# A change to a kernel

A Trainium2 kernel in raw Bass. Each change is traced through the code before it is run; then its result is given, and at the end why.

## The inputs

From the reference program:

~~~python
kernel_name = 'mk_seq_postln_d1_jaxref_r8_93a8d7'
~~~

The reference program's inputs, by name, type and shape:

~~~text
L0_attn_hidden_states: float32 [2, 512, 512]
L0_attn_Wq: float32 [512, 4096]
L0_attn_bq: float32 [4096]
L0_attn_Wk: float32 [512, 1024]
L0_attn_bk: float32 [1024]
L0_attn_Wv: float32 [512, 1024]
L0_attn_bv: float32 [1024]
L0_attn_Wo: float32 [4096, 512]
L0_attn_bo: float32 [512]
L0_ffn_W_base: float32 [512, 512]
L0_ffn_b_base: float32 [512]
L0_ffn_lora_A: float32 [16, 8, 512]
L0_ffn_lora_B: float32 [16, 512, 8]
L0_ffn_router_W: float32 [16, 512]
L0_ffn_router_b: float32 [16]
L0_ffn_domain_prior: float32 [16]
L0_ffn_active: int32 [4]
~~~

## The kernel

This version passes the check below. Parts that the changes do not touch are left out, as marked.

~~~python
import concourse.bass as bass
from concourse import mybir
from contextlib import ExitStack
F32 = mybir.dt.float32
F32R = mybir.dt.float32r
I32 = mybir.dt.int32
ALU = mybir.AluOpType
ACT = mybir.ActivationFunctionType
P = 128
B, S, HID = 2, 512, 512
H, G, D = 32, 8, 128
R = H // G
KT = HID // P
TT = S // P
NT = B * TT
STEPS = B * R
E, RANK = 16, 8
ER = E * RANK
ARW = 256
SCALE = float(D) ** -0.5
# ... lines 21 to 24 left out
OFF = -1.0e37
# ... lines 26 to 31 left out
ROPE_Q = [0, 2, 3, 4, 5, 7, 8, 9]
ROPE_K = {0: 1, 4: 6}
ROPE_PER = 10
# ... lines 35 to 43 stand in the diff
    return 1 if isinstance(g, int) and g < 0 and n == 4 else 0
def q_shift(g, n):
    return -1 if isinstance(g, int) and g == G - 1 and n == 5 else 0
def proj_q(g, n):
    return 4 + PROJ_PER * g + PROJ_Q[n] + q_shift(g, n)
# ... lines 49 to 54 left out
def proj_kv(g, n):
    return 4 + PROJ_PER * g + PROJ_KV[n] + kv_shift(g, n)
# ... lines 57 to 59 left out
    return 3 + ROPE_PER * g + ROPE_K[n] + kv_shift(g, n)
def rope_slot(j):
    return (3 + j) % 2
# ... lines 63 to 69 stand in the diff
    out_v = out.rearrange("b (t p) h -> p (b t) h", p=P)
    wq_v = wq.rearrange("(k p) n -> p k n", p=P)
    wk_v = wk.rearrange("(k p) n -> p k n", p=P)
    wv_v = wv.rearrange("(k p) n -> p k n", p=P)
    wo_v = wo.rearrange("(h d) n -> d h n", d=D)
    ctx = ExitStack()
    with ctx:
# ... lines 77 to 80 left out
        def sem(name):
            return ctx.enter_context(nc.semaphore(name))
        xT_hi = sb("xT_hi", [P, KT, B * S], F32R)
        xT_lo = sb("xT_lo", [P, KT, B * S], F32R)
        acc = sb("acc", [P, NT, HID])
        wq_raw = sb("wq_raw", [P, KT, R * D])
        wk_raw = sb("wk_raw", [P, KT, D])
        wv_raw = sb("wv_raw", [P, KT, D])
        wo_raw = sb("wo_raw", [P, R, HID])
        wq_hi = sb("wq_hi", [P, R, KT, D], F32R)
        wq_lo = sb("wq_lo", [P, R, KT, D], F32R)
        wkv_hi = sb("wkv_hi", [P, 2, KT, D], F32R)
        wkv_lo = sb("wkv_lo", [P, 2, KT, D], F32R)
        wo_hi = sb("wo_hi", [P, R, HID], F32R)
        wo_lo = sb("wo_lo", [P, R, HID], F32R)
        k_hi = sb("k_hi", [P, B, S], F32R)
# ... lines 97 to 109 left out
        cos_sb = sb("cos_sb", [P, S])
        sin_sb = sb("sin_sb", [P, S])
        mask_sb = sb("mask_sb", [P, S])
        ident = sb("ident", [P, P])
        bias_rows = sb("bias_rows", [H + 2 * G, D])
        bias_cols = sb("bias_cols", [P, H + 2 * G])
        row_bias = sb("row_bias", [P, HID])
# ... lines 117 to 119 left out
        rt_raw = sb("rt_raw", [E, HID])
        ids_sb = sb("ids_sb", [P, E])
        act_i = sb("act_i", [P, 4], I32)
        act_f = sb("act_f", [P, 4])
        cnt = sb("cnt", [P, 5, E])
        prior_sb = sb("prior_sb", [P, E])
        rb_sb = sb("rb_sb", [P, E])
        logit_c = sb("logit_c", [P, 4, E])
        neg_half = sb("neg_half", [P, TT])
# ... lines 129 to 132 left out
        sms = sb("sms", [P, 3, TT])
        wb_raw, la_raw, lb_raw = wq_raw, wk_raw, wv_raw
        wbT_hi = wq_hi[:].rearrange("p r k d -> p r (k d)")
        wbT_lo = wq_lo[:].rearrange("p r k d -> p r (k d)")
        ar_hi = wkv_hi[:].rearrange("p a k d -> p (a k d)").rearrange("p (k c) -> p k c", c=ARW)
        ar_lo = wkv_lo[:].rearrange("p a k d -> p (a k d)").rearrange("p (k c) -> p k c", c=ARW)
# ... lines 139 to 142 left out
        sm = rope_cos[:, 0, 0:4 * TT * E].rearrange("p (s t e) -> p s t e", s=4, t=TT)
        ps_proj = [ps("ps_proj0"), ps("ps_proj1")]
        ps_sc = [ps("ps_sc0"), ps("ps_sc1")]
# ... lines 146 to 156 stand in the diff
        zero_done, const_done = sem("zero_done"), sem("const_done")
        wq_hi_d, wq_lo_d = sem("wq_hi_d"), sem("wq_lo_d")
        wk_hi_d, wk_lo_d = sem("wk_hi_d"), sem("wk_lo_d")
        wv_hi_d, wv_lo_d = sem("wv_hi_d"), sem("wv_lo_d")
        wo_hi_d, wo_lo_d = sem("wo_hi_d"), sem("wo_lo_d")
        proj_done, evac_done = sem("proj_done"), sem("evac_done")
        cos_done, sin_done, rope_done = sem("cos_done"), sem("sin_done"), sem("rope_done")
        qk_hi_d, qk_lo_d = sem("qk_hi_d"), sem("qk_lo_d")
        sc_done, max_done, exp_done = sem("sc_done"), sem("max_done"), sem("exp_done")
        rinv_done, p_ready = sem("rinv_done"), sem("p_ready")
        tr_done, tr_hi_d, tr_lo_d = sem("tr_done"), sem("tr_hi_d"), sem("tr_lo_d")
        pv_done, ctx_hi_d, ctx_lo_d = sem("pv_done"), sem("ctx_hi_d"), sem("ctx_lo_d")
        wo_done, acc_done = sem("wo_done"), sem("acc_done")
        dve_chain, ln_done = sem("dve_chain"), sem("ln_done")
        stats_done, ve_done, rstd_done, x1b_done = sem("stats_done"), sem("ve_done"), sem("rstd_done"), sem("x1b_done")
        lb_sorted, pad_done, ln_prior, prior_eps = sem("lb_sorted"), sem("pad_done"), sem("ln_prior"), sem("prior_eps")
        z_done, nmx_done, e_done, zz_done = sem("z_done"), sem("nmx_done"), sem("e_done"), sem("zz_done")
        y_done, y_added, h2_done = sem("y_done"), sem("y_added"), sem("h2_done")
        prep_done, prep_hi_d, prep_lo_d = sem("prep_done"), sem("prep_hi_d"), sem("prep_lo_d")
        late_done, late_hi_d, late_lo_d = sem("late_done"), sem("late_hi_d"), sem("late_lo_d")
        def wait(eng, s, value):
            if isinstance(value, int) and value <= 0:
                return
            eng.wait_ge(s, value)
        def has(g):
# ... lines 182 to 187 stand in the diff
            return nc.tensor.matmul(out_ap, w_lo, m_hi, start=False, stop=last)
        def z_view(i):
            return ps_proj[(i % TT) // 2][:, (i % 2) * ARW:(i % 2 + 1) * ARW]
        def prep_view(k):
            full = ps_proj[k % 2][:]
            if k == PREP_RT:
                return full[:, 0:KT * E].rearrange("p (k c) -> p k c", k=KT)
            if k == PREP_A:
                return full.rearrange("p (k c) -> p k c", k=KT)
# ... lines 197 to 203 left out
        def preps(g, n, place):
            return {(6, 0): (0, 1), (6, 1): (2,), (7, 0): (3, 4), (7, 1): (5, 6)}.get((n, place), ()) if (
                isinstance(g, int) and g == G - 1) else ()
# ... lines 207 to 227 stand in the diff
            sp.dma_start(wb_raw[:], w_base.rearrange("(t p) h -> p t h", p=P)).then_inc(wb_in, 16)
            sp.wait_ge(wk_lo_d, G)
            sp.dma_start(la_raw[:].rearrange("p k d -> p (k d)"), lora_a.rearrange("e r h -> (e r) h")).then_inc(la_in, 16)
# ... lines 231 to 237 stand in the diff
                sp.dma_start(out_v[:, i, :], acc[:, i, :]).then_inc(out_done, 16)
# ... lines 239 to 264 stand in the diff
                if isinstance(proj, int):
                    wait(act, proj_done, proj + 1)
                else:
                    act.wait_ge(proj_done, projs_due)
                    act.reg_add(projs_due, projs_due, 1)
            def rotate(proj, rope, bank, slot, col):
                wait(act, rope_done, rope - 1)
                projected(proj)
                h = D // 2
                act.activation(rope_rot[0:h, slot, :], ps_proj[bank][h:D, :], ACT.Identity,
                               bias=bias_cols[h:D, bass.ds(col, 1)])
                act.activation(rope_rot[h:D, slot, :], ps_proj[bank][0:h, :], ACT.Identity,
                               bias=bias_cols[0:h, bass.ds(col, 1)]).then_inc(evac_done, 1)
            def prep_hi(k):
                wait(act, prep_done, k + 1)
                act.activation(prep_dst(k, wbT_hi, ar_hi, lbT_hi), prep_view(k), ACT.Copy).then_inc(prep_hi_d, 1)
            def step(g, n):
                prev, cur, nxt = has(g)
                if (cur if n else prev):
# ... lines 284 to 288 left out
                    act.activation(ctx_hi[:, b, h, :], ps_ctx[:], ACT.Copy).then_inc(ctx_hi_d, 1)
                if cur:
                    N, t = g * STEPS + n, tr_no(g, TR_P[n])
                    wait(act, pv_done, N)
                    wait(act, tr_done, t + 1)
                    act.activation(pT_hi[:, PT_T3:PT_T0], ps_tr[(1 + TR_P[n]) % 2][:], ACT.Copy).then_inc(tr_hi_d, 1)
                    wait(act, tr_done, t + 2)
                    act.activation(pT_hi[:, PT_T0:PT_T2], ps_tr[TR_P[n] % 2][:], ACT.Copy).then_inc(tr_hi_d, 1)
                has_q = cur if n < 6 else nxt
                if has_q:
# ... lines 299 to 304 stand in the diff
                    wait(act, tr_done, t + 3)
                    act.activation(pT_hi[:, PT_T2:PT_END], ps_tr[(1 + TR_P[n]) % 2][:, 0:256], ACT.Copy).then_inc(tr_hi_d, 1)
                has_s = cur if n < 7 else nxt
                slot = (n + 1) % 2
                def exps(i):
                    return act.activation(prob[:, slot, SCOL[i]:SCOL[i + 1]], prob[:, slot, SCOL[i]:SCOL[i + 1]],
                                          ACT.Exp, bias=negmax[:, slot, i:i + 1], scale=-1.0,
                                          accum_out=rowsum[:, slot, i:i + 1])
                V0 = (g * STEPS + n + 1) * SC_PER
                if has_s:
                    wait(act, max_done, V0 + 1)
                    exps(1)
                    exps(0)
                    wait(act, max_done, V0 + 2)
# ... lines 319 to 324 stand in the diff
                    col = g + H if n == 0 else g + (H + 1)
                    rotate(proj_kv(g, n), rope_k(g, n), bank_kv(g, n), rope_slot(ROPE_K[n] + kv_shift(g, n)), col)
                if n in (2, 6) and (cur if n == 2 else nxt):
                    wait(act, tr_done, (tr_no(g, TR_V[3]) if n == 6 else tr_no(g - 1, TR_V[7])) + 1)
                    projected(proj_kv(g, n))
                    col = g + (H + G) if n == 2 else g + (H + G + 1)
                    act.activation(vT[:], ps_proj[bank_kv(g, n)][:], ACT.Identity,
                                   bias=bias_cols[:, bass.ds(col, 1)]).then_inc(evac_done, 1)
                if (n == 1 and cur) or (n == 5 and nxt):
# ... lines 334 to 337 left out
                    act.activation(k_hi[:, b, :], rope_cos[:, sl, :], ACT.Copy).then_inc(qk_hi_d, 1)
                if has_q:
                    wait(act, rope_done, rope_q(g, n) + 1)
                    wait(act, sc_done, (g * STEPS + n + 1) * SC_PER)
                    act.activation(q_hi[:, n % 2, :], rope_cos[:, rope_slot(ROPE_Q[n] + q_shift(g, n)), :], ACT.Copy).then_inc(qk_hi_d, 1)
                if n in TR_V and (cur if n == 3 else nxt):
                    b = 1 if n == 3 else 0
                    wait(act, tr_done, tr_no(g, TR_V[n]) + 1)
                    wait(act, pv_done, g * STEPS + (0 if n == 3 else R))
                    act.activation(v_hi[:, b, :, :], ps_tr[(1 + TR_V[n]) % 2][:].rearrange("p (t d) -> p t d", t=TT),
                                   ACT.Copy).then_inc(tr_hi_d, 1)
                if cur and n == 3:
                    wait(act, wo_in, 16 * g + 16)
# ... lines 351 to 369 stand in the diff
            act.reg_mov(projs_due, proj_q(1, 0) + 1)
            with act.Fori(1, G - 1) as g:
                for n in range(STEPS):
                    step(g, n)
            for n in range(STEPS):
                step(G - 1, n)
            step(G, 0)
            def x1T_hi(i):
                act.wait_ge(late_done, i + 1)
                act.activation(xT_hi[:, :, i * P:(i + 1) * P], ps_tr[i % 2][:].rearrange("p (k t) -> p k t", k=KT),
                               ACT.Copy).then_inc(late_hi_d, 1)
            def zT_high(b):
                act.wait_ge(late_done, LATE_Z + b + 1)
                act.activation(zT_hi[:, b, :], ps_tr[b][:], ACT.Copy).then_inc(late_hi_d, 1)
            def router_exps(b):
                act.wait_ge(nmx_done, b + 1)
                for t in range(TT):
                    last = act.activation(sm[:, 1, t, :], sm[:, 0, t, :], ACT.Exp, bias=sms[:, 0, t:t + 1], scale=-1.0)
# ... lines 388 to 391 left out
            for i in range(TT, NT):
                x1T_hi(i)
            zT_high(0)
            router_exps(1)
# ... lines 396 to 406 stand in the diff
            def step(g, n):
                prev, cur, nxt = has(g)
                has_k = (n == 1 and cur) or (n == 5 and nxt)
                if has_k:
                    r = rope_k(g, n - 1)
                    sl = rope_slot(ROPE_K[n - 1] + kv_shift(g, n - 1))
                    sine(proj_kv(g, n - 1), r, sl)
                has_q = cur if n < 6 else nxt
                if has_q:
                    sine(proj_q(g, n), rope_q(g, n), rope_slot(ROPE_Q[n] + q_shift(g, n)))
                if has_k:
                    b = 1 if n == 1 else 0
                    wait(pool, qk_hi_d, r + 1)
                    low(k_lo[:, b, :], rope_cos[:, sl, :], k_hi[:, b, :]).then_inc(qk_lo_d, 1)
                if has_q:
                    wait(pool, qk_hi_d, rope_q(g, n) + 1)
                    low(q_lo[:, n % 2, :], rope_cos[:, rope_slot(ROPE_Q[n] + q_shift(g, n)), :],
                        q_hi[:, n % 2, :]).then_inc(qk_lo_d, 1)
                if cur and n == 3:
# ... lines 426 to 438 stand in the diff
                    pool.memset(ar_lo[:, :, ER + E:ARW].bitcast(F32), 0.0).then_inc(pad_done, 1)
                    pool.wait_ge(lb_in, 16)
                    pool.wait_ge(tr_done, tr_no(g, TR_V[3]) + 1)
# ... lines 442 to 458 stand in the diff
                for n in range(STEPS):
                    step(g, n)
            for n in range(STEPS):
                step(G - 1, n)
            pool.wait_ge(bb_in, 16)
            pool.wait_ge(const_done, 1)
            def rstd(c, dst, var):
                pool.wait_ge(ve_done, c + 1)
                pool.tensor_tensor(dst, var, neg_half[:, 0:var.shape[-1]], ALU.pow).then_inc(rstd_done, 1)
            for b in range(B):
                rstd(b, ln1_tmp[:, 1, :], ln1_tmp[:, 0, :])
                for i in range(b * TT, (b + 1) * TT):
                    pool.wait_ge(late_done, i + 1)
                    pool.tensor_tensor(acc[:, i, :], acc[:, i, :], row_bias[:], ALU.add).then_inc(x1b_done, 1)
            for i in range(NT):
                rstd(B + i, lnst[:, i % 2, 9:10], lnst[:, i % 2, 8:9])
        @block.vector
        def _(dve):
            chain = [0]
            def link(ins):
# ... lines 479 to 506 stand in the diff
                wait(dve, evac_done, proj + 1)
                nc.vector.scalar_tensor_tensor(rope_cos[:, slot, :], ps_proj[bank][:], bias_cols[:, bass.ds(col, 1)],
                                               cos_sb[:], ALU.add, ALU.mult).then_inc(cos_done, 1)
            def rope_part2(r, slot):
                wait(dve, cos_done, r + 1)
                wait(dve, sin_done, r + 1)
                nc.vector.tensor_tensor(rope_cos[:, slot, :], rope_cos[:, slot, :], rope_rot[:, slot, :],
                                        ALU.add).then_inc(rope_done, 1)
            def step(g, n):
                prev, cur, nxt = has(g)
                N = g * STEPS + n
                if (cur if n else prev):
                    m = (n - 1) % STEPS
                    wait(dve, ctx_hi_d, N)
                    low(ctx_lo[:, m // R, m % R, :], ps_ctx[:], ctx_hi[:, m // R, m % R, :]).then_inc(ctx_lo_d, 1)
                if cur:
                    t = tr_no(g, TR_P[n])
                    wait(dve, tr_hi_d, t + 1)
                    low(pT_lo[:, PT_T3:PT_T0], ps_tr[(1 + TR_P[n]) % 2][:], pT_hi[:, PT_T3:PT_T0]).then_inc(tr_lo_d, 1)
                    wait(dve, tr_hi_d, t + 2)
                    low(pT_lo[:, PT_T0:PT_T2], ps_tr[TR_P[n] % 2][:], pT_hi[:, PT_T0:PT_T2]).then_inc(tr_lo_d, 1)
                has_k = (n == 1 and cur) or (n == 5 and nxt)
                if has_k:
                    k_slot = rope_slot(ROPE_K[n - 1] + kv_shift(g, n - 1))
                    col = g + H if n == 1 else g + (H + 1)
                    rope_part1(proj_kv(g, n - 1), rope_k(g, n - 1), bank_kv(g, n - 1), k_slot, col)
                if (prev if n <= R else cur):
                    add_tile(g * STEPS + (n - R - 1), (n - R - 1) % STEPS)
                    if isinstance(g, int) and g * STEPS + (n - R - 1) >= STEPS * (G - 1):
# ... lines 536 to 539 left out
                has_s = cur if n < 7 else nxt
                def masked(i, bank, at):
                    w = (i + 1) * P
                    return nc.vector.tensor_tensor_reduce(
                        out=prob[:, slot, SCOL[i]:SCOL[i + 1]], in0=ps_sc[bank][:, at:at + w], in1=mask_sb[:, S - w:S],
                        scale=-SCALE, scalar=BIG, op0=ALU.add, op1=ALU.min, accum_out=negmax[:, slot, i:i + 1])
                def tile_ready(v):
                    if isinstance(g, int):
                        wait(dve, sc_done, (N + 1) * SC_PER + v + 1)
# ... lines 549 to 554 stand in the diff
                    masked(0, (n + 1) % 2, 256).then_inc(max_done, 1)
                    tile_ready(1)
                    masked(2, n % 2, 0).then_inc(max_done, 1)
                has_q = cur if n < 6 else nxt
                if has_q:
# ... lines 560 to 562 left out
                    rope_part1(proj_q(g, n), rope_q(g, n), bank_q(g, n), q_slot, col)
                for k in preps(g, n, 0):
                    prep_lo(k)
                if cur:
                    wait(dve, tr_hi_d, t + 3)
                    low(pT_lo[:, PT_T2:PT_END], ps_tr[(1 + TR_P[n]) % 2][:, 0:256], pT_hi[:, PT_T2:PT_END]).then_inc(tr_lo_d, 1)
# ... lines 569 to 573 left out
                if has_s:
                    for part, (i0, i1) in enumerate(((0, TT - 1), (TT - 1, TT))):
# ... lines 576 to 578 left out
                        for i in range(i0, i1):
                            last = nc.vector.tensor_scalar(prob[:, slot, SCOL[i]:SCOL[i + 1]],
                                                           prob[:, slot, SCOL[i]:SCOL[i + 1]],
                                                           rinv[:, slot, i:i + 1], None, ALU.mult)
# ... lines 583 to 588 stand in the diff
                    low(v_lo[:, b, :, :], ps_tr[(1 + TR_V[n]) % 2][:].rearrange("p (t d) -> p t d", t=TT),
                        v_hi[:, b, :, :]).then_inc(tr_lo_d, 1)
            def prep_lo(k):
                wait(dve, prep_hi_d, k + 1)
                low(prep_dst(k, wbT_lo, ar_lo, lbT_lo), prep_view(k), prep_dst(k, wbT_hi, ar_hi, lbT_hi)).then_inc(prep_lo_d, 1)
            def tile_stats(i):
                dve.wait_ge(acc_done, STEPS * (G - 1) + i + 1)
# ... lines 596 to 602 stand in the diff
                for n in range(STEPS):
                    step(g, n)
            dve.reg_mov(tiles_seen, (STEPS + 1) * SC_PER + 1)
            with dve.Fori(1, G - 1) as g:
                for n in range(STEPS):
                    step(g, n)
            for n in range(STEPS):
                step(G - 1, n)
            step(G, 0)
            def newton(v, y, tmp):
                link(nc.vector.tensor_tensor(tmp[0], v, y, ALU.mult))
                link(nc.vector.tensor_tensor(tmp[1], tmp[0], y, ALU.mult))
                link(nc.vector.tensor_scalar(tmp[2], tmp[1], -0.5, 1.5, ALU.mult, ALU.add))
                link(nc.vector.tensor_tensor(tmp[3], tmp[2], y, ALU.mult))
                return tmp[3]
            def first_norm(b):
# ... lines 619 to 621 left out
                link(last)
                nc.vector.tensor_scalar(ln1_tmp[:, 0, :], ln1_mv[:, :, 1], LN_EPS, None, ALU.add).then_inc(ve_done, 1)
# ... lines 624 to 626 left out
                for t in range(TT):
                    i = b * TT + t
                    nc.vector.tensor_scalar(acc[:, i, :], acc[:, i, :], ln1_mv[:, t, 0:1], r[:, t:t + 1],
                                            ALU.subtract, ALU.mult).then_inc(ln_done, 1)
            def x1T_low(i):
                cols = slice(i * P, (i + 1) * P)
                dve.wait_ge(late_hi_d, i + 1)
                low(xT_lo[:, :, cols], ps_tr[i % 2][:].rearrange("p (k t) -> p k t", k=KT), xT_hi[:, :, cols]).then_inc(late_lo_d, 1)
            def zT_low(b):
                dve.wait_ge(late_hi_d, LATE_Z + b + 1)
                low(zT_lo[:, b, :], ps_tr[b][:], zT_hi[:, b, :]).then_inc(late_lo_d, 1)
# ... lines 638 to 660 left out
            def finish_sum(i):
# ... lines 662 to 664 left out
                nc.vector.tensor_tensor(acc[:, i, :], acc[:, i, :], ps_y[i % TT][:], ALU.add).then_inc(y_added, 1)
# ... lines 666 to 668 left out
                nc.vector.tensor_scalar(st[:, 8:9], st[:, 7:8], LN_EPS, None, ALU.add).then_inc(ve_done, 1)
            def finish_norm(i):
                st = lnst[:, i % 2, :]
                dve.wait_ge(rstd_done, B + i + 1)
                dve.wait_ge(ve_done, B + i + 1)
                r = newton(st[:, 8:9], st[:, 9:10], [st[:, j:j + 1] for j in range(10, 14)])
                nc.vector.tensor_scalar(acc[:, i, :], acc[:, i, :], st[:, 6:7], r, ALU.subtract, ALU.mult).then_inc(h2_done, 1)
            def add_late(t):
                add_tile(STEPS * G - R + t, TT + t, ps_y[t])
# ... lines 678 to 689 left out
            for i in range(TT, NT):
# ... lines 691 to 697 left out
            for i in range(2, NT):
                finish_sum(i)
                finish_norm(i - 1)
            finish_norm(NT - 1)
# ... lines 702 to 716 stand in the diff
                    last = three(ps_proj[bank][:], w_hi[:, k, :], w_lo[:, k, :], xT_hi[:, k, cols], xT_lo[:, k, cols],
                                 k == 0, k == KT - 1)
                last.then_inc(proj_done, 1)
            def tr_free(g, j):
                wait(pe, tr_lo_d, tr_no(g, j) - 1)
# ... lines 722 to 724 left out
            def step(g, n):
                prev, cur, nxt = has(g)
                slot = n % 2
                def p_tile(t, i, at, bank):
                    c = SCOL[i] + t * P
                    return nc.tensor.transpose(ps_tr[bank][:, at:at + P], prob[:, slot, c:c + P], ident[:])
                if cur:
# ... lines 732 to 737 left out
                    last.then_inc(tr_done, 1)
# ... lines 739 to 741 left out
                    last.then_inc(tr_done, 1)
                if cur if n < 6 else nxt:
                    m = (n + 2) % STEPS
                    b, h = m // R, m % R
                    proj_bank_free(g, PROJ_Q[n] + q_shift(g, n), proj_q(g, n))
# ... lines 747 to 752 stand in the diff
                    tr_free(g, j + 2)
                    for i in range(2, TT):
                        last = p_tile(2, i, (i - 2) * P, (1 + j) % 2)
                    last.then_inc(tr_done, 1)
                has_s = cur if n < 7 else nxt
                m = (n + 1) % STEPS
                V0 = (g * STEPS + (n + 1)) * SC_PER
                def scores(i, bank, at):
                    w = max(P * (i + 1), 256)
                    q = slice(i * P, (i + 1) * P)
# ... lines 763 to 768 stand in the diff
                    scores(0, m % 2, 256).then_inc(sc_done, 1)
                    wait(pe, max_done, V0)
                    scores(2, (m + 1) % 2, 0).then_inc(sc_done, 1)
                for k in preps(g, n, 1):
# ... lines 773 to 782 stand in the diff
                if has_out:
                    out_heads(g, n, 0, ahead)
                if has_s:
                    wait(pe, max_done, V0 + 1)
                    scores(3, m % 2, 0).then_inc(sc_done, 1)
                if has_out:
                    out_heads(g, n, ahead, R)
                if n in TR_V and (cur if n == 3 else nxt):
                    wait(pe, evac_done, proj_kv(g, n - 1) + 1)
                    tr_free(g, TR_V[n])
                    for t in range(TT):
                        last = nc.tensor.transpose(ps_tr[(1 + TR_V[n]) % 2][:, t * P:(t + 1) * P], vT[:, t * P:(t + 1) * P], ident[:])
                    last.then_inc(tr_done, 1)
                if cur:
                    N, b = g * STEPS + n, n // R
                    wait(pe, ctx_lo_d, N)
                    wait(pe, tr_lo_d, tr_no(g, TR_P[n]) + 3)
                    for t, s0, c in ((0, 0, PT_T0), (1, 128, PT_T1), (2, 256, PT_T2), (3, 256, PT_ZERO)):
                        w = S - s0
                        last = three(ps_ctx[:, s0:S], v_hi[:, b, t, :], v_lo[:, b, t, :], pT_hi[:, c:c + w], pT_lo[:, c:c + w],
                                     t == 0, t == TT - 1)
                    last.then_inc(pv_done, 1)
            def out_heads(g, n, h0, h1, bank=None):
# ... lines 806 to 809 left out
                for h in range(h0, h1):
# ... lines 811 to 814 left out
                    c = slice(t * P, (t + 1) * P)
                    last = three((bank or ps_out)[:], ctx_hi[:, b, h, c], ctx_lo[:, b, h, c], wo_hi[:, h, :], wo_lo[:, h, :],
# ... lines 817 to 819 left out
            def prep(k):
# ... lines 821 to 825 left out
                if k < KT:
                    wait(pe, wb_in, 16)
                    for t in range(HID // P):
                        last = nc.tensor.transpose(bank[:, t * P:(t + 1) * P], wb_raw[:, t, k * P:(k + 1) * P], ident[:])
                elif k == PREP_A:
                    wait(pe, la_in, 16)
                    for k2 in range(KT):
                        last = nc.tensor.transpose(bank[:, k2 * P:(k2 + 1) * P], la_raw[:, k2, :], ident[:])
                elif k == PREP_RT:
                    wait(pe, rt_in, 16)
                    for k2 in range(KT):
                        last = nc.tensor.transpose(bank[:, k2 * E:(k2 + 1) * E], rt_raw[:, k2 * P:(k2 + 1) * P], ident[0:E, 0:E])
                else:
                    wait(pe, lb_sorted, 1)
                    for j in range(4):
                        last = nc.tensor.transpose(bank[:, j * P:(j + 1) * P], lb_jer[:, j * ER:(j + 1) * ER], ident[:])
# ... lines 842 to 848 stand in the diff
            with pe.Fori(1, G - 1) as g:
                for n in range(STEPS):
                    step(g, n)
            for n in range(STEPS):
                step(G - 1, n)
            def x1_transpose(i):
                wait(pe, ln_done, i + 1)
                if i < 2:
                    wait(pe, tr_lo_d, TR_ALL)
                wait(pe, late_lo_d, i - 1)
                for k in range(KT):
                    last = nc.tensor.transpose(ps_tr[i % 2][:, k * P:(k + 1) * P], acc[:, i, k * P:(k + 1) * P], ident[:])
                last.then_inc(late_done, 1)
            def out_late(t):
                if t == 0:
                    wait(pe, max_done, STEPS * G * SC_PER)
                if t == 2:
                    wait(pe, acc_done, STEPS * G - R)
                if t == 3:
                    wait(pe, ctx_lo_d, STEPS * G)
                out_heads(G, t, 0, R, ps_y[t])
# ... lines 870 to 880 left out
            def dense(i):
                if i < TT:
                    wait(pe, acc_done, STEPS * G - R + i + 1)
# ... lines 884 to 929 left out
def _shape_constants():
    import numpy as np
    half = D // 2
# ... lines 933 to 954 left out
~~~

## The check

Each version is built for the chip and then run in the instruction-level simulator with its race detector on. The run must end, and the outputs must be finite and agree with the reference within bounds. A version can fail by a data race, a semaphore race, a deadlock, NaN or inf, wrong values, a read of memory that it has not written, or a refusal by the build. The simulator fills memory that was never written with NaN and refuses most reads of bytes that still belong to an earlier tile.

## Change 1, to the kernel above

~~~diff
--- before.py
+++ after.py
@@ -35,9 +35,8 @@
 TR_P = [0, 3, 6, 9, 13, 16, 19, 22]
 TR_V = {3: 12, 7: 25}
 TR_PER = 26
-TR_X = NT
 SC_PER = 3
-TR_ALL = TR_X + 1 + TR_PER * (G - 1) + 25
+TR_ALL = 1 + TR_PER * (G - 1) + 25
 PREP_A, PREP_RT, PREP_LB, N_PREP = 4, 5, 6, 7
 LATE_Z = NT
 def kv_shift(g, n):
@@ -63,7 +62,7 @@
 PROJ_ALL = proj_q(G - 1, 5) + 1
 ROPE_ALL = rope_q(G - 1, 5) + 1
 def tr_no(g, j):
-    return TR_X + 1 + TR_PER * g + j
+    return 1 + TR_PER * g + j
 def layer_program(nc, x, wq, bq, wk, bk, wv, bv, wo, bo, w_base, b_base, lora_a, lora_b,
                   router_w, router_b, prior, active, cos_t, sin_t, ident_t, mask_t, ids_t, out):
     x_v = x.rearrange("b (t p) h -> p (b t) h", p=P)
@@ -146,11 +145,13 @@
         ps_tr = [ps("ps_tr0"), ps("ps_tr1")]
         ps_ctx = ps("ps_ctx")
         ps_out = ps("ps_out")
+        ps_x = [*ps_tr, *ps_sc, ps_ctx, ps_out, *ps_tr]
         ps_y = [ps_sc[0], ps_sc[1], ps_out, ps_ctx]
-        x_in = [sem("x_in0"), sem("x_in1")]
+        x_in = [sem(f"x_in{i}") for i in range(TT)] + [sem("x_in_b1")]
+        x_tr, x_hi_d, x_lo_d = sem("x_tr"), sem("x_hi_d"), sem("x_lo_d")
         ident_in, bias_in, rope_in, mask_in = sem("ident_in"), sem("bias_in"), sem("rope_in"), sem("mask_in")
-        bo_in, small_in = sem("bo_in"), sem("small_in")
-        wq_in, wk_in, wv_in, wo_in = sem("wq_in"), sem("wk_in"), sem("wv_in"), sem("wo_in")
+        bo_in, prior_in, small_in = sem("bo_in"), sem("prior_in"), sem("small_in")
+        wq_in, wk_in, wv_in, wo_in = [sem("wq_in0"), sem("wq_in1")], sem("wk_in"), sem("wv_in"), sem("wo_in")
         wb_in, la_in, lb_in, rt_in, bb_in = sem("wb_in"), sem("la_in"), sem("lb_in"), sem("rt_in"), sem("bb_in")
         out_done = sem("out_done")
         bias_tr, bias_done, acc_init = sem("bias_tr"), sem("bias_done"), sem("acc_init")
@@ -182,6 +183,8 @@
             if not isinstance(g, int):
                 return True, True, True
             return 1 <= g <= G, 0 <= g < G, g < G - 1
+        def first(g):
+            return isinstance(g, int) and g < 0
         def three(out_ap, w_hi, w_lo, m_hi, m_lo, first, last):
             nc.tensor.matmul(out_ap, w_hi, m_hi, start=first, stop=False)
             nc.tensor.matmul(out_ap, w_hi, m_lo, start=False, stop=False)
@@ -207,21 +210,38 @@
         block = ctx.enter_context(nc.Block())
         @block.sync
         def _(sp):
-            for b in range(B):
-                sp.dma_start(acc[:, b * TT:(b + 1) * TT, :], x_v[:, b * TT:(b + 1) * TT, :]).then_inc(x_in[b], 16)
-                if b == 0:
-                    sp.dma_start(wk_raw[:], wk_v[:, :, 0:D]).then_inc(wk_in, 16)
-                    sp.dma_start(wq_raw[:], wq_v[:, :, 0:R * D]).then_inc(wq_in, 16)
-                    sp.dma_start(wv_raw[:], wv_v[:, :, 0:D]).then_inc(wv_in, 16)
+            half = R * D // 2
+            def wq_half(i, start):
+                sp.dma_start(wq_raw[:, :, i * half:(i + 1) * half], wq_v[:, :, start]).then_inc(wq_in[i], 16)
+            sp.dma_start(ident[:], ident_t).then_inc(ident_in, 16)
+            sp.dma_start(prior_sb[:], prior.partition_broadcast(P)).then_inc(prior_in, 16)
+            for i in range(TT):
+                sp.dma_start(acc[:, i, :], x_v[:, i, :]).then_inc(x_in[i], 16)
+            sp.dma_start(wk_raw[:], wk_v[:, :, 0:D]).then_inc(wk_in, 16)
+            sp.dma_start(bias_rows[0:H, :], bq.rearrange("(h d) -> h d", d=D)).then_inc(bias_in, 16)
+            sp.dma_start(bias_rows[H:H + G, :], bk.rearrange("(h d) -> h d", d=D)).then_inc(bias_in, 16)
+            sp.dma_start(bias_rows[H + G:H + 2 * G, :], bv.rearrange("(h d) -> h d", d=D)).then_inc(bias_in, 16)
+            wq_half(0, slice(0, half))
+            sp.dma_start(cos_sb[:], cos_t).then_inc(rope_in, 16)
+            sp.dma_start(sin_sb[:], sin_t).then_inc(rope_in, 16)
+            sp.dma_start(wv_raw[:], wv_v[:, :, 0:D]).then_inc(wv_in, 16)
+            sp.dma_start(acc[:, TT:NT, :], x_v[:, TT:NT, :]).then_inc(x_in[TT], 16)
             sp.dma_start(mask_sb[:], mask_t).then_inc(mask_in, 16)
+            wq_half(1, slice(half, 2 * half))
+            sp.dma_start(row_bias[:], bo.partition_broadcast(P)).then_inc(bo_in, 16)
             sp.dma_start(wo_raw[:], wo_v[:, 0:R, :]).then_inc(wo_in, 16)
+            sp.dma_start(rb_sb[:], router_b.partition_broadcast(P)).then_inc(small_in, 16)
+            sp.dma_start(act_i[:], active.partition_broadcast(P)).then_inc(small_in, 16)
+            sp.dma_start(ids_sb[:], ids_t).then_inc(small_in, 16)
+            sp.dma_start(rt_raw[:], router_w).then_inc(rt_in, 16)
             with sp.Fori(1, G) as g:
                 sp.wait_ge(wk_lo_d, g)
                 sp.dma_start(wk_raw[:], wk_v[:, :, bass.ds(g * D, D)]).then_inc(wk_in, 16)
                 sp.wait_ge(wv_lo_d, g)
                 sp.dma_start(wv_raw[:], wv_v[:, :, bass.ds(g * D, D)]).then_inc(wv_in, 16)
                 sp.wait_ge(wq_lo_d, g * R)
-                sp.dma_start(wq_raw[:], wq_v[:, :, bass.ds(g * (R * D), R * D)]).then_inc(wq_in, 16)
+                wq_half(0, bass.ds(g * (R * D), half))
+                wq_half(1, bass.ds(g * (R * D) + half, half))
                 sp.wait_ge(wo_lo_d, g * R)
                 sp.dma_start(wo_raw[:], wo_v[:, bass.ds(g * R, R), :]).then_inc(wo_in, 16)
             sp.wait_ge(wq_lo_d, G * R)
@@ -231,7 +251,7 @@
             sp.wait_ge(wv_lo_d, G)
             sp.dma_start(lb_raw[:].rearrange("p k d -> p (k d)").rearrange("p (e c) -> p e c", e=E),
                          lora_b.rearrange("e (p j) r -> p e (j r)", j=4)).then_inc(lb_in, 16)
-            sp.wait_ge(acc_init, 1)
+            sp.wait_ge(acc_init, NT)
             sp.dma_start(row_bias[:], b_base.partition_broadcast(P)).then_inc(bb_in, 16)
             for i in range(NT):
                 sp.wait_ge(h2_done, i + 1)
@@ -239,26 +259,33 @@
             sp.wait_ge(out_done, 16 * NT)
         @block.scalar
         def _(act):
-            act.dma_start(ident[:], ident_t).then_inc(ident_in, 16)
-            act.dma_start(bias_rows[0:H, :], bq.rearrange("(h d) -> h d", d=D)).then_inc(bias_in, 16)
-            act.dma_start(bias_rows[H:H + G, :], bk.rearrange("(h d) -> h d", d=D)).then_inc(bias_in, 16)
-            act.dma_start(bias_rows[H + G:H + 2 * G, :], bv.rearrange("(h d) -> h d", d=D)).then_inc(bias_in, 16)
-            act.dma_start(cos_sb[:], cos_t).then_inc(rope_in, 16)
-            act.dma_start(sin_sb[:], sin_t).then_inc(rope_in, 16)
-            act.dma_start(prior_sb[:], prior.partition_broadcast(P)).then_inc(small_in, 16)
-            act.dma_start(rb_sb[:], router_b.partition_broadcast(P)).then_inc(small_in, 16)
-            act.dma_start(act_i[:], active.partition_broadcast(P)).then_inc(small_in, 16)
-            act.dma_start(ids_sb[:], ids_t).then_inc(small_in, 16)
-            act.dma_start(row_bias[:], bo.partition_broadcast(P)).then_inc(bo_in, 16)
-            act.dma_start(rt_raw[:], router_w).then_inc(rt_in, 16)
             act.wait_ge(prior_eps, 1)
             act.activation(logit_c[:, 1, :], logit_c[:, 0, :], ACT.Ln).then_inc(ln_prior, 1)
+            act.wait_ge(const_done, 1)
+            act.activation(sms[:, 0, :], neg_half[:], ACT.Exp)
+            def x_high(i):
+                act.wait_ge(x_tr, i + 1)
+                act.activation(xT_hi[:, :, i * P:(i + 1) * P], ps_x[i][:].rearrange("p (k t) -> p k t", k=KT),
+                               ACT.Copy).then_inc(x_hi_d, 1)
+            def wq_high(g, h):
+                wait(act, wq_in[h // 2], 16 * g + 16)
+                act.activation(wq_hi[:, h, :, :], wq_raw[:, :, h * D:(h + 1) * D], ACT.Copy).then_inc(wq_hi_d, 1)
+            def wk_high(g):
+                wait(act, wk_in, 16 * g + 16)
+                act.activation(wkv_hi[:, 0, :, :], wk_raw[:], ACT.Copy).then_inc(wk_hi_d, 1)
+            def wv_high(g):
+                wait(act, wv_in, 16 * g + 16)
+                act.activation(wkv_hi[:, 1, :, :], wv_raw[:], ACT.Copy).then_inc(wv_hi_d, 1)
+            x_high(0)
+            x_high(1)
+            wk_high(0)
+            x_high(2)
+            x_high(3)
             act.wait_ge(bias_tr, 1)
             act.activation(bias_cols[:], ps_out[:, 0:H + 2 * G], ACT.Copy).then_inc(bias_done, 1)
-            for i in range(NT):
-                act.wait_ge(tr_done, i + 1)
-                act.activation(xT_hi[:, :, i * P:(i + 1) * P], ps_tr[i % 2][:].rearrange("p (k t) -> p k t", k=KT),
-                               ACT.Copy).then_inc(tr_hi_d, 1)
+            wq_high(0, 0)
+            wv_high(0)
+            wq_high(0, 1)
             act.wait_ge(bias_done, 1)
             projs_due = act.alloc_register("projs_due")
             def projected(proj):
@@ -299,6 +326,12 @@
                     m = (n + 2) % STEPS
                     col = g * R + m % R if n < 6 else g * R + (R + m % R)
                     rotate(proj_q(g, n), rope_q(g, n), bank_q(g, n), rope_slot(ROPE_Q[n] + q_shift(g, n)), col)
+                if first(g) and n == 6:
+                    x_high(TT)
+                    x_high(TT + 1)
+                if first(g) and n == 7:
+                    wq_high(0, 2)
+                    wq_high(0, 3)
                 for k in preps(g, n, 0):
                     prep_hi(k)
                 if cur:
@@ -319,6 +352,9 @@
                     exps(2).then_inc(exp_done, 1)
                     wait(act, max_done, V0 + 3)
                     exps(3).then_inc(exp_done, 1)
+                if first(g) and n == 7:
+                    x_high(TT + 2)
+                    x_high(TT + 3)
                 for k in preps(g, n, 1):
                     prep_hi(k)
                 if n in (0, 4) and (cur if n == 0 else nxt):
@@ -351,19 +387,17 @@
                     wait(act, wo_done, STEPS * g)
                     for h in range(R):
                         act.activation(wo_hi[:, h, :], wo_raw[:, h, :], ACT.Copy).then_inc(wo_hi_d, 1)
-                if nxt and n == 2:
-                    wait(act, wk_in, 16 * g + 32)
-                    wait(act, proj_done, proj_kv(g, 0) + 1)
-                    act.activation(wkv_hi[:, 0, :, :], wk_raw[:], ACT.Copy).then_inc(wk_hi_d, 1)
-                if nxt and 4 <= n <= 5:
-                    wait(act, wq_in, 16 * g + 32)
-                    for h in (2 * (n - 4), 2 * (n - 4) + 1):
-                        wait(act, proj_done, proj_q(g, h + 2) + 1)
-                        act.activation(wq_hi[:, h, :, :], wq_raw[:, :, h * D:(h + 1) * D], ACT.Copy).then_inc(wq_hi_d, 1)
-                if nxt and n == 4:
-                    wait(act, wv_in, 16 * g + 32)
-                    wait(act, proj_done, proj_kv(g, 2) + 1)
-                    act.activation(wkv_hi[:, 1, :, :], wv_raw[:], ACT.Copy).then_inc(wv_hi_d, 1)
+                if nxt and not first(g):
+                    if n == 2:
+                        wait(act, proj_done, proj_kv(g, 0) + 1)
+                        wk_high(g + 1)
+                    if n in (4, 5):
+                        for h in (2 * (n - 4), 2 * (n - 4) + 1):
+                            wait(act, proj_done, proj_q(g, h + 2) + 1)
+                            wq_high(g + 1, h)
+                    if n == 4:
+                        wait(act, proj_done, proj_kv(g, 2) + 1)
+                        wv_high(g + 1)
             for g in (-1, 0):
                 for n in range(STEPS):
                     step(g, n)
@@ -396,11 +430,20 @@
             zT_high(1)
         @block.gpsimd
         def _(pool):
+            pool.memset(neg_half[:], -0.5).then_inc(const_done, 1)
             pool.memset(pT_hi[:, PT_ZERO:PT_T3].bitcast(F32), 0.0)
             pool.memset(pT_lo[:, PT_ZERO:PT_T3].bitcast(F32), 0.0).then_inc(zero_done, 1)
-            pool.memset(neg_half[:], -0.5).then_inc(const_done, 1)
             def low(dst, full, high):
                 return pool.tensor_tensor(dst, full, high.bitcast(F32), ALU.subtract)
+            def wq_low(g, h):
+                wait(pool, wq_hi_d, g * R + h + 1)
+                low(wq_lo[:, h, :, :], wq_raw[:, :, h * D:(h + 1) * D], wq_hi[:, h, :, :]).then_inc(wq_lo_d, 1)
+            def wk_low(g):
+                wait(pool, wk_hi_d, g + 1)
+                low(wkv_lo[:, 0, :, :], wk_raw[:], wkv_hi[:, 0, :, :]).then_inc(wk_lo_d, 1)
+            def wv_low(g):
+                wait(pool, wv_hi_d, g + 1)
+                low(wkv_lo[:, 1, :, :], wv_raw[:], wkv_hi[:, 1, :, :]).then_inc(wv_lo_d, 1)
             def sine(proj, r, slot):
                 wait(pool, evac_done, proj + 1)
                 pool.tensor_tensor(rope_rot[:, slot, :], rope_rot[:, slot, :], sin_sb[:], ALU.mult).then_inc(sin_done, 1)
@@ -426,13 +469,23 @@
                     for h in range(R):
                         wait(pool, wo_hi_d, g * R + h + 1)
                         low(wo_lo[:, h, :], wo_raw[:, h, :], wo_hi[:, h, :]).then_inc(wo_lo_d, 1)
-                if nxt and n == 2:
-                    wait(pool, wk_hi_d, g + 2)
-                    low(wkv_lo[:, 0, :, :], wk_raw[:], wkv_hi[:, 0, :, :]).then_inc(wk_lo_d, 1)
-                if nxt and 4 <= n <= 5:
-                    for h in (2 * (n - 4), 2 * (n - 4) + 1):
-                        wait(pool, wq_hi_d, g * R + (R + h + 1))
-                        low(wq_lo[:, h, :, :], wq_raw[:, :, h * D:(h + 1) * D], wq_hi[:, h, :, :]).then_inc(wq_lo_d, 1)
+                if nxt and not first(g):
+                    if n == 2:
+                        wk_low(g + 1)
+                    if n in (4, 5):
+                        wq_low(g + 1, 2 * (n - 4))
+                        wq_low(g + 1, 2 * (n - 4) + 1)
+                    if n == 4:
+                        wv_low(g + 1)
+                if first(g) and n == 7:
+                    wq_low(0, 2)
+                    wq_low(0, 3)
+                if isinstance(g, int) and g == 0 and n < TT:
+                    if n == 0:
+                        pool.wait_ge(bo_in, 16)
+                        pool.wait_ge(x_tr, NT)
+                    for i in (2 * n, 2 * n + 1):
+                        pool.tensor_tensor(acc[:, i, :], acc[:, i, :], row_bias[:], ALU.add).then_inc(acc_init, 1)
                 if isinstance(g, int) and g == G - 1 and n == 5:
                     pool.wait_ge(proj_done, proj_kv(g, 2) + 1)
                     pool.memset(ar_hi[:, :, ER + E:ARW].bitcast(F32), 0.0)
@@ -442,17 +495,13 @@
                     pool.tensor_copy(lb_jer[:].rearrange("p (j e r) -> p e j r", j=4, e=E),
                                      lb_raw[:].rearrange("p k d -> p (k d)").rearrange("p (e j r) -> p e j r", e=E, j=4)
                                      ).then_inc(lb_sorted, 1)
-                if nxt and n == 4:
-                    wait(pool, wv_hi_d, g + 2)
-                    low(wkv_lo[:, 1, :, :], wv_raw[:], wkv_hi[:, 1, :, :]).then_inc(wv_lo_d, 1)
+            wk_low(0)
+            wq_low(0, 0)
+            wv_low(0)
+            wq_low(0, 1)
             pool.wait_ge(rope_in, 32)
             for n in range(STEPS):
                 step(-1, n)
-            pool.wait_ge(bo_in, 16)
-            pool.wait_ge(tr_done, NT)
-            for i in range(NT):
-                last = pool.tensor_tensor(acc[:, i, :], acc[:, i, :], row_bias[:], ALU.add)
-            last.then_inc(acc_init, 1)
             for n in range(STEPS):
                 step(0, n)
             with pool.Fori(1, G - 1) as g:
@@ -479,28 +528,29 @@
                 chain[0] += 1
                 ins.then_inc(dve_chain, 1)
                 dve.wait_ge(dve_chain, chain[0])
-            dve.wait_ge(small_in, 64)
+            dve.wait_ge(prior_in, 16)
             nc.vector.tensor_scalar(logit_c[:, 0, :], prior_sb[:], PRIOR_EPS, None, ALU.add).then_inc(prior_eps, 1)
-            link(nc.vector.tensor_copy(act_f[:], act_i[:]))
-            link(nc.vector.tensor_scalar(cnt[:, 0, :], ids_sb[:], act_f[:, 0:1], None, ALU.is_equal))
-            for a in range(1, 4):
-                link(nc.vector.scalar_tensor_tensor(cnt[:, a, :], ids_sb[:], act_f[:, a:a + 1], cnt[:, a - 1, :],
-                                                    ALU.is_equal, ALU.add))
-            link(nc.vector.tensor_scalar(cnt[:, 4, :], cnt[:, 3, :], 0.0, OFF, ALU.is_equal, ALU.mult))
-            dve.wait_ge(ln_prior, 1)
-            link(nc.vector.tensor_tensor(logit_c[:, 2, :], logit_c[:, 1, :], rb_sb[:], ALU.add))
-            link(nc.vector.tensor_tensor(logit_c[:, 3, :], logit_c[:, 2, :], cnt[:, 4, :], ALU.add))
-            n_const = chain[0]
+            def router_constants():
+                dve.wait_ge(small_in, 48)
+                link(nc.vector.tensor_copy(act_f[:], act_i[:]))
+                link(nc.vector.tensor_scalar(cnt[:, 0, :], ids_sb[:], act_f[:, 0:1], None, ALU.is_equal))
+                for a in range(1, 4):
+                    link(nc.vector.scalar_tensor_tensor(cnt[:, a, :], ids_sb[:], act_f[:, a:a + 1], cnt[:, a - 1, :],
+                                                        ALU.is_equal, ALU.add))
+                link(nc.vector.tensor_scalar(cnt[:, 4, :], cnt[:, 3, :], 0.0, OFF, ALU.is_equal, ALU.mult))
+                dve.wait_ge(ln_prior, 1)
+                link(nc.vector.tensor_tensor(logit_c[:, 2, :], logit_c[:, 1, :], rb_sb[:], ALU.add))
+                link(nc.vector.tensor_tensor(logit_c[:, 3, :], logit_c[:, 2, :], cnt[:, 4, :], ALU.add))
             def low(dst, full, high):
                 return nc.vector.tensor_tensor(dst, full, high.bitcast(F32), ALU.subtract)
-            for i in range(NT):
-                dve.wait_ge(tr_hi_d, i + 1)
+            def x_low(i):
+                dve.wait_ge(x_hi_d, i + 1)
                 cols = slice(i * P, (i + 1) * P)
-                low(xT_lo[:, :, cols], ps_tr[i % 2][:].rearrange("p (k t) -> p k t", k=KT),
-                    xT_hi[:, :, cols]).then_inc(tr_lo_d, 1)
+                low(xT_lo[:, :, cols], ps_x[i][:].rearrange("p (k t) -> p k t", k=KT), xT_hi[:, :, cols]).then_inc(x_lo_d, 1)
+            for i in range(TT):
+                x_low(i)
             dve.wait_ge(bias_done, 1)
             dve.wait_ge(rope_in, 32)
-            dve.wait_ge(mask_in, 16)
             tiles_seen = dve.alloc_register("score_tiles")
             def rope_part1(proj, r, bank, slot, col):
                 wait(dve, qk_lo_d, r - 1)
@@ -549,6 +599,8 @@
                     else:
                         dve.wait_ge(sc_done, tiles_seen)
                         dve.reg_add(tiles_seen, tiles_seen, 1)
+                if first(g) and n == 7:
+                    dve.wait_ge(mask_in, 16)
                 if has_s:
                     tile_ready(0)
                     masked(1, (n + 1) % 2, 0)
@@ -583,6 +635,11 @@
                     last.then_inc(p_ready, 1)
                 for k in preps(g, n, 1):
                     prep_lo(k)
+                if first(g) and n >= 6:
+                    x_low(TT + 2 * (n - 6))
+                    x_low(TT + 2 * (n - 6) + 1)
+                if isinstance(g, int) and g == G - 1 and n == 7:
+                    router_constants()
                 if n in TR_V and (cur if n == 3 else nxt):
                     b = 1 if n == 3 else 0
                     wait(dve, tr_hi_d, tr_no(g, TR_V[n]) + 1)
@@ -596,7 +653,7 @@
                 nc.vector.bn_stats(ln1_stats[:, i % TT, :], acc[:, i, :]).then_inc(stats_done, 1)
             def add_tile(w, tile, bank=None):
                 if isinstance(w, int) and w < NT:
-                    wait(dve, acc_init, 1)
+                    wait(dve, acc_init, w + 1)
                 wait(dve, wo_done, w + 1)
                 nc.vector.tensor_tensor(acc[:, tile, :], acc[:, tile, :], (bank or ps_out)[:], ALU.add).then_inc(acc_done, 1)
             for g in (-1, 0):
@@ -702,15 +759,19 @@
         @block.tensor
         def _(pe):
             pe.wait_ge(ident_in, 16)
+            def x_transpose(i):
+                pe.wait_ge(x_in[min(i, TT)], 16)
+                if i == TT + 1:
+                    pe.wait_ge(bias_done, 1)
+                if i >= TT + 2:
+                    pe.wait_ge(x_lo_d, i - TT - 1)
+                for k in range(KT):
+                    last = nc.tensor.transpose(ps_x[i][:, k * P:(k + 1) * P], acc[:, i, k * P:(k + 1) * P], ident[:])
+                last.then_inc(x_tr, 1)
+            for i in range(TT):
+                x_transpose(i)
             pe.wait_ge(bias_in, 48)
             nc.tensor.transpose(ps_out[:, 0:H + 2 * G], bias_rows[:], ident[0:H + 2 * G, 0:H + 2 * G]).then_inc(bias_tr, 1)
-            for i in range(NT):
-                if i % TT == 0:
-                    pe.wait_ge(x_in[i // TT], 16)
-                wait(pe, tr_lo_d, i - 1)
-                for k in range(KT):
-                    last = nc.tensor.transpose(ps_tr[i % 2][:, k * P:(k + 1) * P], acc[:, i, k * P:(k + 1) * P], ident[:])
-                last.then_inc(tr_done, 1)
             def project(w_hi, w_lo, b, bank):
                 cols = slice(b * S, (b + 1) * S)
                 for k in range(KT):
@@ -747,6 +808,9 @@
                     if b == 0:
                         wait(pe, wq_lo_d, g * R + (R + h + 1) if n >= 6 else g * R + (h + 1))
                     project(wq_hi[:, h, :, :], wq_lo[:, h, :, :], b, bank_q(g, n))
+                if first(g) and n >= 6:
+                    x_transpose(TT + 2 * (n - 6))
+                    x_transpose(TT + 2 * (n - 6) + 1)
                 for k in preps(g, n, 0):
                     prep(k)
                 if cur:
@@ -763,6 +827,8 @@
                     return three(ps_sc[bank][:, at:at + w], q_hi[:, m % 2, q], q_lo[:, m % 2, q],
                                  k_hi[:, m // R, 0:w], k_lo[:, m // R, 0:w], True, True)
                 if has_s:
+                    if first(g):
+                        wait(pe, x_lo_d, TT)
                     wait(pe, qk_lo_d, (rope_q(g, n - 1) if n else rope_q(g - 1, 7)) + 1)
                     wait(pe, max_done, V0 - 1)
                     scores(1, m % 2, 0)
@@ -773,10 +839,12 @@
                     prep(k)
                 if n % 2 == 0 and (cur if n < 4 else nxt):
                     proj_bank_free(g, PROJ_KV[n] + kv_shift(g, n), proj_kv(g, n))
+                    if isinstance(g, int) and g == 0 and n == 0:
+                        wait(pe, x_lo_d, NT)
                     which = 0 if n in (0, 4) else 1
                     wait(pe, wk_lo_d if which == 0 else wv_lo_d, g + (1 if n < 4 else 2))
                     if isinstance(g, int) and g < 0 and n == 4:
-                        wait(pe, tr_lo_d, TT)
+                        wait(pe, x_lo_d, TT)
                     project(wkv_hi[:, which, :, :], wkv_lo[:, which, :, :], 1 if n < 4 else 0, bank_kv(g, n))
                 has_out = prev if n <= 3 else cur
                 ahead = 1 if n % 2 else 0
@@ -842,7 +910,6 @@
                 last.then_inc(prep_done, 1)
             for n in range(STEPS):
                 step(-1, n)
-            pe.wait_ge(bias_done, 1)
             pe.wait_ge(zero_done, 1)
             for n in range(STEPS):
                 step(0, n)
~~~

### Trace

1. The diff, hunk by hunk.
- Constants and `tr_no`: `TR_X` (8) goes; x tiles no longer count in `tr_done`, `tr_hi_d`, `tr_lo_d`.
- Allocation: `ps_x = [*ps_tr, *ps_sc, ps_ctx, ps_out, *ps_tr]`; `x_in` becomes five semaphores; new `x_tr`, `x_hi_d`, `x_lo_d`, `prior_in`; `wq_in` splits in two.
- `first(g)`: true for g = -1.
- sync: all loads on one queue, x tiles 0 to 3 one by one, tiles 4 to 7 in one DMA, `wq_raw` in halves; `acc_init` waits for NT.
- scalar: a table-warming Exp into `sms`, `x_high`, `wq_high`, `wk_high`, `wv_high`; x tiles 4, 5 at step (-1, 6), tiles 6, 7 at (-1, 7) after the exps.
- gpsimd: `const_done` first, the weight lows as functions, row bias added at g = 0, n < 4.
- vector: `router_constants` moved to (G-1, 7); `x_low` 0 to 3 first, 4 to 7 at steps (-1, 6) and (-1, 7); the mask wait at (-1, 7).
- tensor: `x_transpose` 0 to 3, then the bias, then tiles 4, 5 at (-1, 6) and 6, 7 at (-1, 7); x_lo_d waits before the scores and before the kv projection of (0, 0).

2. Input DMAs. `x_in[min(i, TT)]` gives one semaphore for each of tiles 0 to 3 and x_in[4] for 4 to 7, one DMA each, waited at 16. `small_in` now has three DMAs and a wait of 48; `bias_in` three and 48; `rope_in` two and 32. All are full totals, so no partial count can satisfy them. `wq_in[i]` rises by 16 per group; the DMA of group 1 waits `wq_lo_d` at 4, and `wq_low` of heads 0 to 3 follows `wq_high`, which waited on both halves. The earlier DMA has landed, so the counts cannot mix. Closed by `sp.wait_ge(wq_lo_d, g * R)`.

3. First x tiles. PE writes tr0, tr1, sc0, sc1 for i = 0..3, then the bias into ps_out. ACT copies each after `x_tr` i+1, DVE subtracts after `x_hi_d` i+1. i = 4 uses ps_ctx, unused before; i = 5 uses ps_out. Can tile 5 overwrite the bias? `if i == TT + 1: pe.wait_ge(bias_done, 1)` closes it. i = 6 waits x_lo_d 1 (tile 0 out of tr0), i = 7 waits x_lo_d 2 (tile 1 out of tr1). Closed.

4. Weights in the prologue. PE at (-1, 4) waits `wk_lo_d` g+2 = 1, given by `wk_low(0)`. At (-1, 6), m = 0, head 0 needs wq_lo_d = -4+4+0+1 = 1; at (-1, 7) head 1 needs 2. Pool gives both before its steps. V at (-1, 6) needs wv_lo_d 1, also given. Heads 2, 3 come from pool at (-1, 7) and are needed at (0, 0) and (0, 1), where the wait is wq_lo_d 3 and 4. No cycle shows.

5. Readers of the later x tiles. The first projection with b = 1 is K at (0, 0); it waits `x_lo_d` NT = 8. Closed for data. Pool adds the bias into acc only after `pool.wait_ge(x_tr, NT)`, and DVE `add_tile` w waits `acc_init` w+1 for w = 0, 1 and 2, where w is an int; the later tiles are added inside the Fori, after DVE's `sin_done` wait of (0, 4), which Pool raises behind its adds. Pool's adds are issued in order, each with its own increment. Closed.

6. Score banks. The scores of (-1, 7) go into sc0 and sc1, which held tiles 2 and 3. `wait(pe, x_lo_d, TT)` closes that.

7. Transpose banks after x. Before the change, tr_no(-1, 25) = 8+1-26+25 = 8, so `tr_free` waited `tr_lo_d` at 7: tile 6 was out of tr0. Now tr_no(-1, 25) = 1-26+25 = 0, and `wait(pe, tr_lo_d, tr_no(g, j) - 1)` has the value -1, which `wait` skips. The V transposes at (-1, 7) write `ps_tr[(1 + TR_V[n]) % 2]` = ps_tr[26 % 2] = ps_tr[0]. `ps_x[6]` is also ps_tr[0]. Does another wait hold V until tile 6 is read?

8. PE order at (-1, 7): Q projection, x_transpose(6), x_transpose(7), wait x_lo_d 4, the qk_lo_d wait, scores(1), scores(0) (sc_done 1), max_done wait V0 = 0 skipped, scores(2) (sc_done 2), wait max_done 1, scores(3) (sc_done 3). `has_out` is false. Then `wait(pe, evac_done, proj_kv(g, n - 1) + 1)`, the evacuation of V into vT, which ACT does at step (-1, 6). Then the four V transposes into tr0.

9. ACT order at (-1, 7): rotate Q, wq_high 2 and 3, exps after max_done 1, 2 and 3, then `x_high(TT + 2)`, the read of tr0. max_done 3 needs DVE's masked tile 3, which needs scores(3). So ACT reads tile 6 only after scores(3) has completed and been masked and after exps(3) is issued, while the V transposes directly follow scores(3) on PE with no wait on `x_hi_d` or `x_lo_d`. DVE's `x_low(6)` comes later still. `max_done` 1 and `evac_done` both precede `x_high(6)`. Nothing orders the V write after these two reads.

10. Could left-out lines hold it? Lines 722 to 724 stand after the `tr_free` wait and the change does not touch them, so they cannot name the new `x_lo_d`. The printed body between `tr_free` and the transposes holds no other wait. The suspicion stands: PE overwrites tr0 while ACT and DVE still have to read it. The Trainium skill says on PSUM that two engines on one bank and quadrant at once raise a collision error, and that semaphores must guard the bank.

11. The other bank. At (0, 0) the P transposes start with j = 0, bank 1, and tr_no(0, 0) - 1 = 0 gives no wait. Tile 7 lies in tr1. The `x_lo_d` NT wait stands later in that step, before the K projection. Lines 732 to 741 are left out in part, but they too are unchanged; `p_ready` is incremented by DVE before `x_low(7)`. The same gap appears there.

12. Remaining places. The Exp into `sms` reads neg_half after `const_done`, and `sms` is rewritten late. `router_constants` runs at (G-1, 7), before `router_exps`. The lines that used `n_const` are left out, so its removal cannot be judged. ps_ctx and ps_out are first reused at g = 0: the x_lo_d 8 wait precedes the PV matmuls of (0, 0) on the same queue. Closed.

13. Weighing. No deadlock appears on the path to (-1, 7): PE does not wait for tiles 6 and 7 until (0, 0). The first fault is the unordered write of the V transposes into ps_tr0 against the reads of x tile 6. It is present on every schedule and sits in the prologue. Wrong values would follow from it, but the race detector should meet the pair first. The forecast is a data race.

Verdict before the run: it fails with a data race (chance of passing: 4 in 100).

### Result

The version failed with a data race.

~~~text
PsumBankConflict: PSUM bank conflict (core 0): Activation READ(ps_tr0) and the earlier PE WRITE(ps_tr0) both use PSUM bank 4, partitions 0-31, and nothing orders them: the earlier instruction is PE instruction #97 and engine Activation is only synchronized with PE instructions through #93.
Prior Instruction I-3089 :  PE Matmult out=[dt.float32@ps_tr0_set+384:[[512, 128], [1, 128]]] in=[dt.float32@ident_set:[[128, 128], [1, 128]], dt.float32@vT_set+384:[[512, 128], [1, 128]]] start_tensor_calc=True stop_tensor_calc=True is_transpose=True tile_size=(128, 128) tile_position=(0, 0)  update:S[tr_done]++1
Current Instruction I-191 : ACT Activation wait:S[x_tr]>=7 out=[dt.float32r@xT_hi_set+768:[[4096, 128], [1024, 4], [1, 128]]] in=[dt.float32@ps_tr0_set:[[512, 128], [1, 512]], 0, 1, 0] func=ActivationFunctionType.Copy  update:S[x_hi_d]++1
~~~

## Trying a fix

Steps 7 to 9: PE #97 is the last V transpose of (-1, 7), I-191 is `x_high(6)` reading bank 4, synchronized only through #93 by `x_tr`>=7. V must wait for `x_lo_d`; the count NT also covers ps_tr1, the gap of step 11, by queue order.

~~~diff
--- before.py
+++ after.py
@@ -858,4 +858,6 @@
                 if n in TR_V and (cur if n == 3 else nxt):
                     wait(pe, evac_done, proj_kv(g, n - 1) + 1)
+                    if first(g):
+                        wait(pe, x_lo_d, NT)
                     tr_free(g, TR_V[n])
                     for t in range(TT):
~~~

`x_low` follows `x_high` by `x_hi_d`, so `x_lo_d` at 8 puts both reads of tiles 6 and 7 before V and before the P transposes of (0, 0). The new risk is a deadlock, but `x_transpose(7)` and `scores(3)` precede the wait on PE, and DVE reaches `x_low(7)` before it needs V. What remains is a second fault that the first one hid, perhaps in left-out lines. Chance of passing: 87 in 100.

The patched version passed the check.

The run confirms that one wait closes the race and brings no deadlock in the simulator; the patched version was not run on a chip. The patch cures the fault. V needs only 7, so it gives up the overlap of V with the reads of tile 7; the rest of the change stays. That the eighth count was needed for ps_tr1 was not tested alone and rests partly on left-out lines. The try named the wrong wait for #93: the four V transposes are #94 to #97, so #93 is the last matmul of `scores(3)`, and ACT is ordered after it by `max_done` 3, while `x_tr`>=7 reaches only the end of `x_transpose(6)`.

## Why change 1 failed

The deciding rule is that two engines must not touch one PSUM bank and quadrant at once without an order. The simulator enforces it, and the Trainium skill on PSUM gives a hardware error for such an overlap. Before the change `tr_free` supplied the order, because the x tiles still counted in `tr_lo_d`. A chip can also lose tile 6 to the V data.

The trace in hindsight. Steps 7 to 9 decided it, and step 7 holds on a recount.
Step 10 inferred from their being unchanged that the left-out lines after `tr_free` hold no such wait; the message confirms that nothing there orders the pair.
Step 11 named a second gap, tile 7 in tr1 against the P transposes of (0, 0). The message does not show it. In the patched version PE has already waited `x_lo_d` at 8 at (-1, 7), so it is closed there.
Step 12 is wrong that left-out lines used `n_const`: the change leaves those lines as they were, and the patched version no longer defines the name, yet builds and passes, so no line that runs uses it.

To carry over. When some users of a buffer, in PSUM or SBUF, are moved off a shared counter onto their own semaphores, recompute every wait that used the old offset, and check that each later reuse of the buffer is still ordered after the moved readers, by whatever chain of waits.
